# Order of the first block product and the low-rank pass in each token group, across the PE, ACT, DVE and DMA streams

A Trainium2 kernel in raw Bass, reviewed for correctness before it was run.

## The reference

~~~python
import numpy as np
import jax
import jax.numpy as jnp
def _softmax(x, axis=-1):
    return jax.nn.softmax(x, axis=axis)
def _gelu(x):
    return jax.nn.gelu(x, approximate=True)
def _silu(x):
    return jax.nn.silu(x)
def _sigmoid(x):
    return jax.nn.sigmoid(x)
def _layernorm(x, axis=-1, eps=1e-05):
    m = jnp.mean(x, axis=axis, keepdims=True)
    v = jnp.var(x, axis=axis, keepdims=True)
    return (x - m) / jnp.sqrt(v + eps)
def _scatter_add(tgt, idx, src, axis=0):
    return tgt.at[idx].add(src)
def _segment_sum(src, seg, n):
    return jax.ops.segment_sum(src, seg, n)
kernel_name = 'mk_cond_resid_d4_seqx_r4_27de65'
def setup_inputs(seed: int=0):
    np.random.seed(seed)
    _w = jnp.asarray
    def _rec_inputs():
        import jax
        import jax.numpy as jnp
        _rk = jax.random.key(seed)
        x = -0.000125 + 0.9999 * jax.random.normal(jax.random.fold_in(_rk, 1), (8, 256, 1024), jnp.float32)
        _lenS = 256 - jax.random.randint(jax.random.fold_in(_rk, 7), (8,), 0, max(1, 256 // 4) + 1, jnp.int32)
        _lenS2 = 256 - jax.random.randint(jax.random.fold_in(_rk, 8), (8,), 0, max(1, 256 // 4) + 1, jnp.int32)
        condB_codebook = -0.0625 + 0.715345 * jax.random.normal(jax.random.fold_in(_rk, 11), (8,), jnp.float32)
        itok_B_0_7 = jax.random.randint(jax.random.fold_in(_rk, 12), (8,), 0, 8, jnp.int32)
        itok_B_0_23 = jax.random.randint(jax.random.fold_in(_rk, 13), (8,), 0, 24, jnp.int32)
        itok_B_0_15 = jax.random.randint(jax.random.fold_in(_rk, 14), (8,), 0, 16, jnp.int32)
        return (x, condB_codebook, itok_B_0_7, itok_B_0_23, itok_B_0_15)
    x, condB_codebook, itok_B_0_7, itok_B_0_23, itok_B_0_15 = _rec_inputs()
    def _L0_cond_setup():
        import jax, jax.numpy as jnp
        import numpy as np
        GROUP = 128
        LORA_ALPHA = 32.0
        LORA_RANK = 64
        key = jax.random.key(seed)
        k1, k2, k3, k4 = jax.random.split(key, 4)
        O, I = (1024, 1024)
        x = jax.random.normal(k1, (4, 512, I), dtype=jnp.float32)
        weight = jax.random.normal(k2, (O, I), dtype=jnp.float32) * 0.02
        wg = weight.reshape(O, I // GROUP, GROUP)
        scale_log = jnp.log(jnp.clip(jnp.max(jnp.abs(wg), axis=2, keepdims=True), 1e-05))
        codebook = jnp.array([-1.0, -0.25, 0.0, 1.0], dtype=jnp.float32)
        lora_A = jax.random.normal(k3, (LORA_RANK, I), dtype=jnp.float32) * 0.02
        lora_B = jax.random.normal(k4, (O, LORA_RANK), dtype=jnp.float32) * 0.02
        return {'x': x, 'weight': weight, 'scale_log': scale_log, 'codebook': codebook, 'lora_A': lora_A, 'lora_B': lora_B}
    _L0_cond_all = _L0_cond_setup()
    _L0_cond_in = {k: v for k, v in _L0_cond_all.items() if k in ('weight', 'scale_log', 'lora_A', 'lora_B')}
    del _L0_cond_all
    def _L1_cond_setup():
        import jax, jax.numpy as jnp
        import numpy as np
        TOP_K = 2
        LANG_BIAS = 5.0
        SCALING = 32.0 / 16.0
        LANGUAGE_PAD_ID = -1
        key = jax.random.key(seed)
        ks = jax.random.split(key, 6)
        B, T, D, O, E, R = (4, 512, 1024, 1024, 8, 16)
        x = jax.random.normal(ks[0], (B, T, D), dtype=jnp.float32)
        language_ids = jax.random.randint(ks[1], (B,), 0, E).astype(jnp.int64)
        W = jax.random.normal(ks[2], (O, D), dtype=jnp.float32) * (1.0 / np.sqrt(D))
        Wr = jax.random.normal(ks[3], (E, D), dtype=jnp.float32) * (1.0 / np.sqrt(D))
        A = jax.random.normal(ks[4], (E, R, D), dtype=jnp.float32) * (1.0 / np.sqrt(D))
        Bm = jax.random.normal(ks[5], (O, R), dtype=jnp.float32) * 0.0
        Bm = jnp.broadcast_to(Bm, (E, O, R)) + jax.random.normal(ks[5], (E, O, R), dtype=jnp.float32) * 0.02
        return {'x': x, 'language_ids': language_ids, 'W': W, 'Wr': Wr, 'A': A, 'B': Bm}
    _L1_cond_all = _L1_cond_setup()
    _L1_cond_in = {k: v for k, v in _L1_cond_all.items() if k in ('W', 'Wr', 'A', 'B')}
    del _L1_cond_all
    def _L2_cond_setup():
        import jax, jax.numpy as jnp
        import numpy as np
        R = 16
        ALPHA = 32
        SCALING = ALPHA / R
        SLOTS = 32
        IN_F = 1024
        OUT_F = 1024
        B, T = (8, 256)
        key = jax.random.key(seed)
        k1, k2, k3, k4, k5, k6 = jax.random.split(key, 6)
        x = jax.random.normal(k1, (B, T, IN_F), dtype=jnp.float32)
        adapter_mapping = jax.random.randint(k2, (B,), 0, SLOTS, dtype=jnp.int32)
        W = jax.random.normal(k3, (OUT_F, IN_F), dtype=jnp.float32) * 0.02
        b = jax.random.normal(k4, (OUT_F,), dtype=jnp.float32) * 0.02
        lora_As = jax.random.normal(k5, (SLOTS, IN_F, R), dtype=jnp.float32) * 0.02
        lora_Bs = jax.random.normal(k6, (SLOTS, R, OUT_F), dtype=jnp.float32) * 0.02
        return {'x': x, 'adapter_mapping': adapter_mapping, 'W': W, 'b': b, 'lora_As': lora_As, 'lora_Bs': lora_Bs}
    _L2_cond_all = _L2_cond_setup()
    _L2_cond_in = {k: v for k, v in _L2_cond_all.items() if k in ('W', 'b', 'lora_As', 'lora_Bs')}
    del _L2_cond_all
    def _L3_cond_setup():
        import jax, jax.numpy as jnp
        import numpy as np
        MAX_LORAS = 16
        IN, OUT = (1024, 1024)
        B, S = (8, 512)
        key = jax.random.key(seed)
        k1, k2, k3 = jax.random.split(key, 3)
        x = jax.random.normal(k1, (B, S, IN), dtype=jnp.float32)
        adapter_ids = jax.random.randint(k2, (B,), 0, MAX_LORAS)
        weight = jax.random.normal(k3, (MAX_LORAS, OUT, IN), dtype=jnp.float32) * 0.02
        return {'x': x, 'adapter_ids': adapter_ids, 'weight': weight}
    _L3_cond_all = _L3_cond_setup()
    _L3_cond_in = {k: v for k, v in _L3_cond_all.items() if k in ('weight',)}
    del _L3_cond_all
    return {'x': x, 'condB_codebook': condB_codebook, 'itok_B_0_7': itok_B_0_7, 'itok_B_0_23': itok_B_0_23, 'itok_B_0_15': itok_B_0_15, 'L0_cond_weight': _L0_cond_in['weight'], 'L0_cond_scale_log': _L0_cond_in['scale_log'], 'L0_cond_lora_A': _L0_cond_in['lora_A'], 'L0_cond_lora_B': _L0_cond_in['lora_B'], 'L1_cond_W': _L1_cond_in['W'], 'L1_cond_Wr': _L1_cond_in['Wr'], 'L1_cond_A': _L1_cond_in['A'], 'L1_cond_B': _L1_cond_in['B'], 'L2_cond_W': _L2_cond_in['W'], 'L2_cond_b': _L2_cond_in['b'], 'L2_cond_lora_As': _L2_cond_in['lora_As'], 'L2_cond_lora_Bs': _L2_cond_in['lora_Bs'], 'L3_cond_weight': _L3_cond_in['weight']}
def reference(x, condB_codebook, itok_B_0_7, itok_B_0_23, itok_B_0_15, L0_cond_weight, L0_cond_scale_log, L0_cond_lora_A, L0_cond_lora_B, L1_cond_W, L1_cond_Wr, L1_cond_A, L1_cond_B, L2_cond_W, L2_cond_b, L2_cond_lora_As, L2_cond_lora_Bs, L3_cond_weight):
    import jax
    import jax.numpy as jnp
    def _L0_cond_ref(x, weight, scale_log, codebook, lora_A, lora_B):
        import jax, jax.numpy as jnp
        import numpy as np
        GROUP = 128
        LORA_ALPHA = 32.0
        LORA_RANK = 64
        O, I = weight.shape
        lora_delta = lora_B @ lora_A * (LORA_ALPHA / LORA_RANK)
        cb = codebook / jnp.clip(jnp.max(jnp.abs(codebook)), 1e-08)
        scale = jnp.exp(scale_log)
        wg = (weight + lora_delta).reshape(O, I // GROUP, GROUP)
        normalized = wg / scale
        thresholds = (cb[:-1] + cb[1:]) * 0.5
        idx = jnp.searchsorted(thresholds, normalized, side='left')
        quantized = cb[idx]
        w = jax.lax.stop_gradient(quantized - normalized) + normalized
        w_q = (w * scale).reshape(O, I)
        w_eff = w_q + lora_delta
        return x @ w_eff.T
    def _L1_cond_ref(x, language_ids, W, Wr, A, B):
        import jax, jax.numpy as jnp
        import numpy as np
        TOP_K = 2
        LANG_BIAS = 5.0
        SCALING = 32.0 / 16.0
        LANGUAGE_PAD_ID = -1
        base = jnp.einsum('btd,od->bto', x, W)
        E = Wr.shape[0]
        logits = jnp.einsum('btd,ed->bte', x.astype(jnp.float32), Wr.astype(jnp.float32))
        expert_targets = language_ids
        valid = expert_targets >= 0
        tgt = jnp.where(valid, expert_targets, 0)
        bias = jax.nn.one_hot(tgt, E, dtype=logits.dtype) * LANG_BIAS
        bias = jnp.where(valid[:, None], bias, 0.0)
        logits = logits + bias[:, None, :]
        topw, topi = jax.lax.top_k(logits, TOP_K)
        weights = jax.nn.softmax(topw, axis=-1)
        gates = jnp.sum(jax.nn.one_hot(topi, E, dtype=weights.dtype) * weights[..., None], axis=-2)
        gates = gates.astype(x.dtype)
        h = jnp.einsum('btd,erd->bter', x, A)
        lora_out = jnp.einsum('bter,bte,eor->bto', h, gates, B)
        return base + SCALING * lora_out
    def _L2_cond_ref(x, adapter_mapping, W, b, lora_As, lora_Bs):
        import jax, jax.numpy as jnp
        import numpy as np
        R = 16
        ALPHA = 32
        SCALING = ALPHA / R
        SLOTS = 32
        IN_F = 1024
        OUT_F = 1024
        B, T = (8, 256)
        base_out = jnp.einsum('bti,oi->bto', x, W) + b
        A = lora_As[adapter_mapping]
        Bm = lora_Bs[adapter_mapping]
        lora_h = jnp.einsum('bti,bir->btr', x, A)
        lora_out = jnp.einsum('btr,bro->bto', lora_h, Bm)
        return base_out + lora_out * SCALING
    def _L3_cond_ref(x, adapter_ids, weight):
        import jax, jax.numpy as jnp
        import numpy as np
        MAX_LORAS = 16
        IN, OUT = (1024, 1024)
        B, S = (8, 512)
        w = weight[adapter_ids]
        return jnp.einsum('bsi,boi->bso', x, w)
    x = x + _L0_cond_ref(x, L0_cond_weight, L0_cond_scale_log, condB_codebook, L0_cond_lora_A, L0_cond_lora_B)
    x = x + _L1_cond_ref(x, itok_B_0_7, L1_cond_W, L1_cond_Wr, L1_cond_A, L1_cond_B)
    x = x + _L2_cond_ref(x, itok_B_0_23, L2_cond_W, L2_cond_b, L2_cond_lora_As, L2_cond_lora_Bs)
    x = x + _L3_cond_ref(x, itok_B_0_15, L3_cond_weight)
    return x
_drawn_inputs = setup_inputs
def setup_inputs(seed=0):
    import zlib
    import numpy as np
    out = dict(_drawn_inputs(seed))
    spreads = {}
    factors = {'L1_cond_Wr': 3.97, 'L2_cond_b': 7.196}
    for name, (base, spread) in spreads.items():
        noise = np.random.default_rng([zlib.crc32(name.encode()), seed]).standard_normal(out[name].shape)
        drawn = base * np.exp(spread * noise) if base else spread * noise
        out[name] = jnp.asarray(drawn.astype(out[name].dtype))
    for name, factor in factors.items():
        out[name] = (out[name] * factor).astype(out[name].dtype)
    return out
~~~

## The kernel before

This version passed the check below.

Parts that the change does not touch are left out, as marked.

~~~python
from contextlib import ExitStack
import concourse.bass as bass
from concourse import mybir
F32 = mybir.dt.float32
F32R = mybir.dt.float32r
I32 = mybir.dt.int32
ALU = mybir.AluOpType
ACT = mybir.ActivationFunctionType
AX_X = mybir.AxisListType.X
P = 128
D = 1024
KT = D // P
NB = 8
TB = 256
TG = 512
G = NB * TB // TG
NE = 8
R1 = 16
ER = NE * R1
R0 = 64
R2 = 16
NL = 8
U0 = D
A0 = U0 + NB * R2
EC = A0 + ER + NE
EW = EC + R2 + 8
ES = EC + 8
TW = ER + NE + R2
SLOT = [7 if i == 1 else 3 + i // 2 if i % 2 else i // 2 for i in range(NB)]
TILE_AT = [A0, A0 - R2]
A_AT, WR_AT, NOW_AT = [0, R2], [ER, R2 + ER], [ER + NE, 0]
LEFT = [(0, 384), (384, 512), (896, 256)]
RIGHT = [(0, 384), (384, 512), (896, 392)]
assert sum(LEFT[2]) == A0 and sum(RIGHT[2]) == EC
CHUNK_OF = [0, 0, 0, 1, 1, 1, 1, 2]
W2_ORDER = [(2, 3, 1, 0), (0, 1, 2, 3), (0,)]
RAW = 4
WARM_UP = (8, 1, 1)
DVE_DIAG = 1
LEVELS = NL - 1
PAIRS = KT // 2
ROUNDS = LEVELS + 5
CHUNKS = ([(0, m, c) for c in range(3) for m in range(2)] + [(0, m, c) for m in range(2, KT) for c in range(3)]
          + [(1, m, c) for m in range(KT) for c in ((2, 0, 1) if m == KT - 1 else (0, 1, 2))])
N1 = 3 * KT
TILE_DONE = [max(n for n, (s, m, _) in enumerate(CHUNKS) if (s, m) == divmod(i, KT)) + 1 for i in range(2 * KT)]
HALF_K, TB2 = KT // 2, TB
E_OPS = ["A11", "S1", "S2", "S4", "S3", "A12", "A22"]
X_OPS = ["B11", "B12", "B21", "B22", "T1", "T2", "T3", "T4"]
PRODUCTS = [("A11", "B11", 0), ("S1", "T1", 2), ("S2", "T2", 0), ("S4", "B22", 2), ("S3", "T3", 0), ("A12", "B21", 4),
            ("A22", "T4", 0)]
NP = len(PRODUCTS)
BR_AFTER = {2: 1, 4: 2}
BR_BANK = [1, 4, 1]
CHUNK_BANK = [0, 2, 3, 5, 0, 2] + [(n + 3) % 6 for n in range(6, 2 * N1)]
LORA_EARLY = [0, 1, 4, 5, 2, 3, 6, 7]
LORA_AFTER = {8: 8, 9: 9, 11: 10, 12: 11, 15: 12, 16: 13, 18: 14, 19: 15}
ROUNDS_FIRST = 8
ROUNDS_IN = {2: 5, 3: 4, 4: 5, 5: 4, 6: 4, 7: 0, 8: 2, 9: 5, 10: 5, 11: 5, 12: 1}
# ... lines 60 to 106 left out
def build(nc, x, cb, lang, id2, id3, w0, scale_log, lora_a, lora_bt, w1, wrt, at, bcat,
          w2t, b, las, lbs, w3t, y):
    plan = phase1_plan()
    with ExitStack() as ctx:
        def sb(name, shape, dt):
            return ctx.enter_context(nc.sbuf_tensor(name, shape, dt))
        def sem(name):
            return ctx.enter_context(nc.semaphore(name))
        with ExitStack() as whole:
            def place(name, shape):
                return whole.enter_context(nc.sbuf_tensor(name, shape, F32))
# ... lines 118 to 154 left out
        ps = ctx.enter_context(nc.psum_tensor("ps", [P, 8, 512], F32))
# ... lines 156 to 165 left out
        x_lo = {op: lo_slot(x_both, i) for i, op in enumerate(X_OPS)}
        x_hi = {"B11": lo_slot(x_pair, 0), "B12": lo_slot(x_pair, 1), "B21": pair_slot(ring_hi, 0),
                "B22": pair_slot(ring_lo, 0), "T1": pair_slot(ring_hi, 1), "T2": pair_slot(ring_lo, 1)}
        x_hi["T3"], x_hi["T4"] = x_hi["B12"], x_hi["T1"]
# ... lines 170 to 172 left out
        x3_lo = [[x3_block(mid, 4096, o, j) for j in range(2)] for o in range(2)]
        x3_sum = [[x3_block(mid_w, 4096, o, j) for j in range(2)] for o in range(2)]
        weight = [[e_lo_w[:, 4 * k:4 * k + 4, 512 * o:512 * (o + 1)] for k in range(2)] for o in range(2)]
        slot_hi = [e_hi[:, 4 * i:4 * i + 4, 0:512] for i in range(2)]
# ... lines 177 to 180 left out
        s3_whole = tmp[:, :, :]
        e_whole = {"A11": weight[0][0], "S1": s1_whole, "S2": s2_whole, "S4": s4_whole, "S3": s3_whole,
                   "A12": weight[0][1], "A22": weight[1][1]}
        w3_ring_hi = [e_hi[:, 4 + i, 0:512] for i in range(4)]
# ... lines 185 to 267 left out
        op_lo = sem("op_lo")
        prod = sem("prod")
        c_copy = sem("c_copy")
        c_sum = sem("c_sum")
# ... lines 272 to 278 left out
        bs_done = sem("bs_done")
        t_done = sem("t_done")
        gate = sem("gate")
        e_exp = sem("e_exp")
# ... lines 283 to 304 left out
        SET_END, BIAS_END = 19, 4
        HALF = [slice(0, 512), slice(512, D)]
        Y_BANKS = [[4, 0, 5, 1], [6, 2, 7, 3]]
        W3_CREDIT, BS_CREDIT = 2 * RAW, 2
        GATE_STEPS, GATE_DV = 21, 14
# ... lines 310 to 329 left out
        def _(sp):
# ... lines 331 to 351 left out
                load_bcat(kk)
            load_w1(1)
            for kk in range(4):
                load_w2(sp, 1, kk)
            load_lora_a(sp, 1)
            sp.dma_start(scl[:, :, :], scale_log).then_inc(s_scale, 16)
            sp.dma_start(cbt[:, 0, :], cb.rearrange("(o n) -> o n", o=1).to_broadcast([P, NL])
                         ).then_inc(s_scale, 16)
            load_w2(sp, 2, 0)
            sp.dma_start(ids_sb[0:1, 0, :], id2.rearrange("(o n) -> o n", o=1)).then_inc(s_ids, 16)
            sp.dma_start(ids_sb[0:1, 1, :], id3.rearrange("(o n) -> o n", o=1)).then_inc(s_ids, 16)
            load_w0(0)
            load_w0(1)
            sp.wait_ge(s_ids, 32)
            for i in range(NB):
                a = sp.value_load(ids_sb[0:1, 0, i:i + 1], min_val=0, max_val=las.shape[0] - 1)
                sp.dma_start(as_raw[:, SLOT[i] * P:(SLOT[i] + 1) * P],
                             las[bass.ds(a, 1)].rearrange("a p c -> p (a c)")).then_inc(s_as, 16)
            load_w1(2)
            sp.dma_start(a_raw, at.rearrange("p (k t) -> p k t", t=P)).then_inc(s_a, 16)
            load_w0(2)
            load_w0(3)
            sp.dma_start(wr_raw[:, :, :], wrt).then_inc(s_a, 16)
            sp.dma_start(lang_i[:, :], lang.rearrange("(o n) -> o n", o=1).to_broadcast([P, NB])
                         ).then_inc(s_small, 16)
            sp.dma_start(bias_col[:, :], b).then_inc(s_small, 16)
            for m in range(3, KT):
                load_w1(m)
                if m == 3:
                    sp.wait_ge(as_lo, 1)
                    load_w0(4)
                if m == 4:
                    sp.wait_ge(a_lo, 2)
                    load_w0(5)
            for m in (6, 7):
                sp.wait_ge(ring_down, m + 1)
                load_w0(m)
            def load_x(g, op):
                i = X_OPS.index(op)
                if g == 0:
                    sp.wait_ge(ring_down, KT + i + 1)
                elif op == "B12":
                    sp.wait_ge(t_done, g)
                else:
                    sp.wait_ge(prod, NP * (g - 1) + {"B11": 1, "B22": 4, "B21": 6}[op])
                k, j = divmod(i, 2)
                sp.dma_start(x_whole[op], x[g:g + 1].rearrange("g p (k t) -> p (g k) t", t=TG)
                             [:, 4 * k:4 * k + 4, TB2 * j:TB2 * (j + 1)]).then_inc(s_x[op], 16)
            def load_w3(g, j, k):
                slot = k % RAW
                a = sp.value_load(ids_sb[0:1, 1, 2 * g + j:2 * g + j + 1], min_val=0,
                                  max_val=w3t.shape[0] - 1)
                sp.wait_ge(w3_lo, 2 * (16 * g + 8 * j + k + 1))
                sp.dma_start(raw[:, slot, :], w3t[bass.ds(a, 1), k * P:(k + 1) * P, :]
                             .rearrange("a p c -> p (a c)")).then_inc(s_w3[slot], 16)
            def load_bs(g):
                for j in range(2):
                    a = sp.value_load(ids_sb[0:1, 0, 2 * g + j:2 * g + j + 1], min_val=0,
                                      max_val=lbs.shape[0] - 1)
                    sp.wait_ge(bs_done, 2 * (g + 1))
                    for c in range(3):
                        sp.dma_start(bs_raw[32 * c + R2 * j:32 * c + R2 * (j + 1), :],
                                     lbs[bass.ds(a, 1)].rearrange("a r c -> (a r) c")).then_inc(s_bs, 16)
            def group(g, last):
                for k in range(RAW):
                    load_w3(g, 0, k)
                load_bs(g)
                if not last:
                    for op in ("B11", "B12", "B22", "B21"):
                        load_x(g + 1, op)
                for k in range(RAW, KT):
                    load_w3(g, 0, k)
                for k in range(KT):
                    load_w3(g, 1, k)
            for op in X_OPS[:4]:
                load_x(0, op)
            for g in range(G):
                group(g, g == G - 1)
            sp.wait_ge(y_odd, 1)
            sp.dma_start(y[4 * G - 1:4 * G, :, 0:512].rearrange("t p c -> p (t c)"), tmp[:, 1, :]).then_inc(y_out[1], 16)
            sp.wait_ge(y_odd, 3)
            sp.dma_start(y[4 * G - 1:4 * G, :, 768:D].rearrange("t p c -> p (t c)"), tmp[:, 3, 256:512]
                         ).then_inc(y_end, 16)
        @block.gpsimd
        def _(pool):
            pool.memset(ident[:, :], 0.0).then_inc(s_ident, 1)
            pool.iota(iota_i[:, :], pattern=[[1, NE]], base=0, channel_multiplier=0).then_inc(s_iota, 1)
            pool.wait_ge(s_ident, 1)
            pool.affine_select(out=ident[:, :], in_=ident[:, :], compare_op=ALU.not_equal, fill=1.0, base=0,
                               pattern=[[-1, P]], channel_multiplier=1).then_inc(s_ident, 1)
            for j in range(2):
# ... lines 443 to 491 left out
            pool.wait_ge(e2_down, 4)
            now(0, True)
            pool.wait_ge(q_dve, step_of(PAIRS - 1, ROUNDS - 1, 1))
            pool.memset(h2_tok[:, :, :], 0.0).then_inc(h2_clear, 1)
# ... lines 496 to 498 left out
        def _(act):
# ... lines 500 to 539 left out
            def split_x(g, op):
                i = X_OPS.index(op)
                if i < 4:
                    if g:
                        act.wait_ge(prod, NP * g)
                    elif i >= 2:
                        act.wait_ge(chunk_mm, TILE_DONE[2 * KT - 2])
                    act.wait_ge(s_x[op], 16 * (g + 1))
                else:
                    act.wait_ge(t_add, 4 * g + {"T1": 1, "T3": 2, "T2": 3, "T4": 4}[op])
                    if op == "T3":
                        act.wait_ge(t_done, g + 1)
                    elif op == "T4":
                        act.wait_ge(prod, NP * g + 2)
                    elif g == 0:
                        act.wait_ge(chunk_mm, 2 * N1)
                act.activation(x_hi[op], x_whole[op], ACT.Copy).then_inc(x_hi_done, 1)
            def split_weight(g, op):
                i = E_OPS.index(op)
                if op in ("S1", "S2", "S4", "S3"):
                    act.wait_ge(e_add, 4 * g + {"S1": 1, "S2": 2, "S4": 3, "S3": 4}[op])
                if i >= 2:
                    act.wait_ge(prod, NP * g + i - 1)
                elif i == 0 and g:
                    act.wait_ge(prod, NP * g)
                elif i == 0:
                    act.wait_ge(chunk_mm, 2 * N1)
# ... lines 567 to 569 left out
            for item in plan:
# ... lines 571 to 633 left out
                    split_x(0, X_OPS[item[1]])
                elif what == "a11":
                    split_weight(0, "A11")
            def split_w3(g, j, k):
                act.wait_ge(w3_diag, 16 * g + 8 * j + k + 1)
                n = 2 * g + j
                for h in range(2):
                    old = 2 * k + h - 4
                    if old >= 0:
                        act.wait_ge(ring_free, (2 * KT - 2) * n + old + 1)
                    elif j == 0:
                        act.wait_ge(prod, NP * g + 6)
                    elif old < -2:
                        act.wait_ge(ring_free, (2 * KT - 2) * n + old + 3)
                    else:
                        act.wait_ge(y_mm, 4 * (n - 1) + 2 * (old + 3))
                    act.activation(w3_ring_hi[(2 * k + h) % 4], raw[:, k % RAW, h * 512:(h + 1) * 512],
                                   ACT.Copy).then_inc(w3_hi, 1)
            def y_evac(g, j, i):
                n = 8 * g + 4 * j + i
                h, t = divmod(i, 2)
                act.wait_ge(y_mm, n + 1)
                if n >= 4:
                    act.wait_ge(y_out[i], 16 * (2 * g + j))
                act.activation(tmp[:, i, :], ps[:, Y_BANKS[j][2 * t + h], :], ACT.Copy).then_inc(y_free, 1)
                act.wait_ge(y_free, n + 1)
                act.dma_start(y[4 * g + 2 * j + t:4 * g + 2 * j + t + 1, :, h * 512:(h + 1) * 512]
                              .rearrange("t p c -> p (t c)"), tmp[:, i, :]).then_inc(y_out[i], 16)
            def y_last(i):
                h, t = divmod(i, 2)
                act.wait_ge(y_mm, 8 * G - 4 + i + 1)
                act.wait_ge(y_out[i], 16 * (2 * G - 1))
                act.activation(tmp[:, i, :], ps[:, Y_BANKS[1][2 * t + h], :], ACT.Copy).then_inc(y_even, 1)
                act.wait_ge(y_even, h + 1)
                act.dma_start(y[4 * G - 2 + t:4 * G - 1 + t, :, h * 512:(h + 1) * 512]
                              .rearrange("t p c -> p (t c)"), tmp[:, i, :]).then_inc(y_out[i], 16)
            def keep(bank, to, at):
                for m in range(4):
                    ins = act.activation(to[:, m, :], ps[:, bank + m // 2, TB2 * (m % 2):TB2 * (m % 2 + 1)], ACT.Identity,
                                         bias=bias_col[:, at + m:at + m + 1])
                ins.then_inc(c_copy, 1)
            def split_x3(o, j):
                act.activation(x3_hi[o][j], x3_sum[o][j], ACT.Copy).then_inc(x3_hi_done, 1)
            def group(g, last):
                split_weight(g, "S1")
                act.wait_ge(t_done, g + 1)
                act.activation(tok, ps[:, 4:8, TW:2 * TW], ACT.Copy).then_inc(part_done, 1)
                split_x(g, "T3")
                split_weight(g, "S2")
                act.wait_ge(prod, NP * g + 1)
                keep(0, x3_sum[0][0], 0)
                act.wait_ge(s_bs, 96 * (g + 1))
                for h in range(2):
                    act.activation(bs_half[h], bs_raw[:, h * 512:(h + 1) * 512], ACT.Copy).then_inc(bs_hi1, 1)
                split_weight(g, "S4")
                act.wait_ge(prod, NP * g + 2)
                keep(2, x3_sum[1][1], 4)
                split_x(g, "T4")
                split_weight(g, "S3")
                act.wait_ge(prod, NP * g + 3)
                keep(0, x3_sum[0][1], 0)
                act.wait_ge(tok_done, g + 1)
                act.wait_ge(h2_clear, 1)
                for j in range(2):
                    act.activation(h2_tok[:, 2 * j:2 * j + 2, R2 * j:R2 * (j + 1)],
                                   tok[:, 2 * j:2 * j + 2, NOW_AT[j]:NOW_AT[j] + R2], ACT.Copy).then_inc(h2_tok_done, 1)
                act.wait_ge(gate, GATE_STEPS * g + GATE_DV)
                act.activation(gw[:, 1, :], gw[:, 0, :], ACT.Exp).then_inc(e_exp, 1)
                split_weight(g, "A12")
                split_weight(g, "A22")
                act.wait_ge(gt_mm, g + 1)
                act.activation(gt_hi, ps[:, 7, :], ACT.Copy).then_inc(gt_hi_done, 1)
                for t in range(4):
                    act.activation(h2_sum[:, t * P:(t + 1) * P], ps[32 * t:32 * (t + 1), 6, 0:P], ACT.Copy, scale=2.0
                                   ).then_inc(h2_turned, 1)
                act.wait_ge(h2_summed, 2 * (g + 1))
                for i in range(2):
                    act.activation(h2_k[32 * i:32 * (i + 1), :], h2_sum, ACT.Copy).then_inc(h2_hi_done, 1)
                split_w3(g, 0, 0)
                split_w3(g, 0, 1)
                act.wait_ge(c_sum, 4 * g + 2)
                split_x3(0, 0)
                act.wait_ge(gate_mm, 4 * g + 2)
                keep(0, x3_sum[1][0], 4)
                act.wait_ge(c_copy, 4 * g + 4)
                split_x3(1, 0)
                act.wait_ge(c_sum, 4 * g + 3)
                split_x3(0, 1)
                act.wait_ge(c_sum, 4 * g + 4)
                split_x3(1, 1)
                for k in range(2, KT):
                    split_w3(g, 0, k)
                    if k >= 4 and not last:
                        split_x(g + 1, X_OPS[k - 4])
                split_w3(g, 1, 0)
                for k in range(1, KT):
# ... lines 730 to 736 left out
                if not last:
                    split_weight(g + 1, "A11")
                for i in range(4):
                    if not last:
# ... lines 741 to 753 left out
        def _(dve):
# ... lines 755 to 836 left out
            def add_x(g):
                if g:
                    dve.wait_ge(prod, NP * g)
                else:
                    dve.wait_ge(ring_down, 2 * KT)
                dve.wait_ge(s_x["B11"], 16 * (g + 1))
                dve.wait_ge(s_x["B12"], 16 * (g + 1))
                dve.tensor_tensor(x_whole["T1"], x_whole["B12"], x_whole["B11"], ALU.subtract).then_inc(t_add, 1)
                dve.wait_ge(s_x["B22"], 16 * (g + 1))
                dve.tensor_tensor(x_whole["T3"], x_whole["B22"], x_whole["B12"], ALU.subtract).then_inc(t_add, 1)
# ... lines 847 to 852 left out
            def split_x(g, op):
                dve.wait_ge(x_hi_done, 8 * g + X_OPS.index(op) + 1)
                dve.wait_ge(t_add, 4 * g + 4)
                minus(x_lo[op], x_whole[op], x_hi[op]).then_inc(x_lo_done, 1)
            def split_weight(g, op):
                i = E_OPS.index(op)
                for h in range(2):
                    ks = slice(2 * h, 2 * h + 2)
                    dve.wait_ge(op_hi, 2 * NP * g + 2 * i + h + 1)
                    minus(slot_lo[i % 2][:, ks, :], e_whole[op][:, ks, :], slot_hi[i % 2][:, ks, :]).then_inc(op_lo, 1)
            n_w2 = n_e1 = n_e2 = 0
            for item in plan:
# ... lines 865 to 947 left out
                elif what == "a11":
                    split_weight(0, "A11")
            dve.wait_ge(chunk_out, 2 * N1)
            dve.sem_inc(bs_done, BS_CREDIT)
# ... lines 952 to 957 left out
            def gating(g):
# ... lines 959 to 972 left out
                    if i == 1:
                        step(dve.scalar_tensor_tensor(out=lg[:, :, :], in0=oh[:, 0, :, :], scalar=-3.0e38,
                                                      in1=lg[:, :, :], op0=ALU.mult, op1=ALU.add))
                    step(dve.tensor_reduce(mx[:, i, :], lg[:, :, :], AX_X, ALU.max))
                    step(dve.tensor_tensor(oh[:, 2, :, :], lg[:, :, :],
                                           mx[:, i, :].unsqueeze(2).to_broadcast([P, 4, NE]), ALU.is_equal))
                    step(dve.scalar_tensor_tensor(out=oh[:, 2, :, :], in0=oh[:, 2, :, :], scalar=-float(NE),
                                                  in1=io, op0=ALU.mult, op1=ALU.add))
                    step(dve.tensor_reduce(mx[:, 2 + i, :], oh[:, 2, :, :], AX_X, ALU.min))
                    step(dve.tensor_tensor(oh[:, i, :, :], oh[:, 2, :, :],
                                           mx[:, 2 + i, :].unsqueeze(2).to_broadcast([P, 4, NE]), ALU.is_equal))
                step(dve.tensor_tensor(gw[:, 0, :], mx[:, 1, :], mx[:, 0, :], ALU.subtract))
                assert n[0] == GATE_DV
                split_weight(g, "S3")
                dve.wait_ge(e_exp, g + 1)
                step(dve.tensor_scalar(gw[:, 2, :], gw[:, 1, :], 1.0, None, ALU.add))
                step(dve.reciprocal(gw[:, 3, :], gw[:, 2, :]))
                step(dve.tensor_scalar(gw[:, 4, :], gw[:, 3, :], 2.0, None, ALU.mult))
                step(dve.tensor_tensor(gw[:, 5, :], gw[:, 4, :], gw[:, 1, :], ALU.mult))
                for i in range(2):
                    step(dve.tensor_tensor(oh[:, i, :, :], oh[:, i, :, :],
                                           gw[:, 4 + i, :].unsqueeze(2).to_broadcast([P, 4, NE]), ALU.mult))
                step(dve.tensor_tensor(oh[:, 2, :, :], oh[:, 0, :, :], oh[:, 1, :, :], ALU.add))
                for j in range(2):
                    for t in range(2):
                        part = tok[:, 2 * j + t, A_AT[j]:A_AT[j] + ER].rearrange("p (e r) -> p e r", e=NE)
                        step_ins = dve.tensor_tensor(
                            part, part, oh[:, 2, 2 * j + t, :].unsqueeze(2).to_broadcast([P, NE, R1]), ALU.mult)
                        step_ins.then_inc(g_done, 1)
                assert n[0] == GATE_STEPS, n[0]
            def sum_block(bank, with_, to):
                return dve.tensor_tensor(to.rearrange("p (a k) t -> p a (k t)", a=2), ps[:, bank:bank + 2, :],
                                         with_.rearrange("p (a k) t -> p a (k t)", a=2), ALU.add).then_inc(c_sum, 1)
            def split_x3(g, n, o, j):
                dve.wait_ge(x3_hi_done, 4 * g + n + 1)
                minus(x3_lo[o][j], x3_sum[o][j], x3_hi[o][j]).then_inc(x3_done, 1)
            def group(g, last):
                if g:
                    dve.wait_ge(y_mm, 8 * g)
                dve.tensor_tensor(s1_whole, weight[1][0], weight[1][1], ALU.add).then_inc(e_add, 1)
                dve.wait_ge(e_add, 4 * g + 1)
                dve.tensor_tensor(s2_whole, s1_whole, weight[0][0], ALU.subtract).then_inc(e_add, 1)
                dve.wait_ge(e_add, 4 * g + 2)
                split_weight(g, "S1")
                dve.tensor_tensor(s4_whole, weight[0][1], s2_whole, ALU.subtract).then_inc(e_add, 1)
                split_x(g, "T3")
                split_weight(g, "S2")
                if g:
                    for i in range(4):
                        dve.wait_ge(y_out[i], 16 * 2 * g)
                dve.tensor_tensor(s3_whole, weight[0][0], weight[1][0], ALU.subtract).then_inc(e_add, 1)
                split_weight(g, "S4")
                gating(g)
                split_weight(g, "A12")
                for h in range(2):
                    dve.wait_ge(bs_hi1, 2 * g + h + 1)
                    v = bs_half[h][32:64, :]
                    minus(v, bs_raw[32:64, h * 512:(h + 1) * 512], v).then_inc(bs_done, 1)
                split_x(g, "T4")
                dve.wait_ge(prod, NP * g + 5)
                dve.wait_ge(c_copy, 4 * g + 2)
                sum_block(0, x3_sum[1][1], x3_sum[1][1])
                dve.wait_ge(gt_hi_done, g + 1)
                minus(gt_lo, ps[:, 7, :], gt_hi).then_inc(gt_done, 1)
                split_weight(g, "A22")
                dve.wait_ge(h2t_mm, g + 1)
                dve.wait_ge(h2_turned, 4 * (g + 1))
                for i in range(2):
                    dve.scalar_tensor_tensor(out=h2_sum, in0=ps[32 * i:32 * (i + 1), 6, :], scalar=2.0, in1=h2_sum,
                                             op0=ALU.mult, op1=ALU.add).then_inc(h2_summed, 1)
                    dve.wait_ge(h2_summed, 2 * g + i + 1)
                dve.wait_ge(h2_hi_done, 2 * (g + 1))
                minus(h2_k[64:96, :], h2_sum, h2_k[0:32, :]).then_inc(h2_done, 1)
                split_w3(g, 0, 0)
                split_w3(g, 0, 1)
                dve.wait_ge(gate_mm, 4 * g + 1)
                dve.wait_ge(c_copy, 4 * g + 1)
                sum_block(4, x3_sum[0][0], x3_sum[0][0])
                split_x3(g, 0, 0, 0)
                dve.wait_ge(gate_mm, 4 * g + 3)
                dve.wait_ge(c_copy, 4 * g + 3)
                sum_block(2, x3_sum[0][1], x3_sum[0][1])
                split_x3(g, 1, 1, 0)
                dve.wait_ge(gate_mm, 4 * g + 4)
                dve.wait_ge(c_sum, 4 * g + 1)
                sum_block(6, x3_sum[1][1], x3_sum[1][1])
                split_x3(g, 2, 0, 1)
                split_x3(g, 3, 1, 1)
                for k in range(2, KT):
                    split_w3(g, 0, k)
                    if k == 3 and not last:
                        add_x(g + 1)
# ... lines 1065 to 1072 left out
                if not last:
                    split_weight(g + 1, "A11")
                if last:
                    for i in (1, 3):
# ... lines 1077 to 1087 left out
        def _(pe):
# ... lines 1089 to 1092 left out
            def lora_pass(u, low):
                p, q = divmod(u, 4)
                a_cols = slice(2 * P * p, 2 * P * (p + 1))
                for i in range(2):
                    b_cols = slice((2 * q + i) * P, (2 * q + i + 1) * P)
                    ins = pe.matmul(ps[:, lora_bank(u), 2 * P * i:2 * P * (i + 1)], stack_b[:, b_cols],
                                    (stack_a, stack_al)[low][:, a_cols], start=not low and i == 0, stop=bool(low),
                                    skip_group_check=True)
                if low:
                    ins.then_inc(delta_mm, 1)
# ... lines 1103 to 1169 left out
            def warm_up(n):
                for _ in range(n):
                    pe.matmul(ps[:, 7, 0:P], ident[:, :], ident[:, :], start=True, stop=True)
            pe.wait_ge(s_ident, 4)
            warm_up(WARM_UP[0])
# ... lines 1175 to 1191 left out
            for n in range(1, 2 * N1):
# ... lines 1193 to 1195 left out
                if n in LORA_AFTER:
# ... lines 1197 to 1199 left out
                    lora(LORA_AFTER[n])
            def low_rank(g):
                pe.wait_ge(x_lo_done, 8 * g + 4)
                pe.wait_ge(now_ready, 6 * (g + 1))
# ... lines 1204 to 1206 left out
                for t in range(4):
# ... lines 1208 to 1211 left out
                    for k in range(KT):
                        block = f"B{k // 4 + 1}{t // 2 + 1}"
                        pe.matmul(ps[:, 4 + t, 0:TW], x_lo[block][:, k % 4, cols], e_hi[:, k, ecols],
                                  start=k == 0, stop=False, skip_group_check=True)
                        ins = pe.matmul(ps[:, 4 + t, 0:2 * TW].rearrange("p (h c) -> p h c", h=2),
                                        x_hi[block][:, k % 4, cols], e_both[:, k, :, ecols],
                                        start=False, stop=k == KT - 1, skip_group_check=True)
                ins.then_inc(t_done, 1)
            def tile_of(bank, m):
                return ps[:, bank + m // 2, TB2 * (m % 2):TB2 * (m % 2 + 1)]
            def block_product(g, i, start):
                e, xs, bank = PRODUCTS[i]
                s = i % 2
                pe.wait_ge(x_lo_done, 8 * g + max(4, X_OPS.index(xs) + 1))
                for k in range(4):
                    if k % 2 == 0:
                        pe.wait_ge(op_lo, 2 * NP * g + 2 * i + k // 2 + 1)
                    for m in range(4):
                        cols = slice(m * P, (m + 1) * P)
                        ins = product(tile_of(bank, m), (slot_hi[s][:, k, cols], slot_lo[s][:, k, cols]),
                                      (x_hi[xs][:, k, :], x_lo[xs][:, k, :]), start and k == 0 and m % 2 == 0, k == 3,
                                      skip_group_check=True)
                ins.then_inc(prod, 1)
            def gates(g, o, j, bank, start):
                ts = slice(TB2 * j, TB2 * (j + 1))
                for m in range(4):
                    cols = slice((4 * o + m) * P, (4 * o + m + 1) * P)
                    product(tile_of(bank, m), (br_hi[:, cols], br_lo[:, cols]), (gt_hi[:, ts], gt_lo[:, ts]),
                            start and m % 2 == 0, False, skip_group_check=True)
                    ins = pe.matmul(tile_of(bank, m), bs_half[o][:, m * P:(m + 1) * P], h2_k[:, ts],
                                    start=False, stop=True, skip_group_check=True)
                ins.then_inc(gate_mm, 1)
            def turn_h2(g):
                pe.wait_ge(h2_tok_done, 2 * (g + 1))
                pe.matmul(ps[:, 6, 0:P], h2_tok.rearrange("p t c -> p (t c)"), ident[:, :],
                          start=True, stop=True, is_transpose=True, skip_group_check=True)
            def turn_g(g):
                pe.wait_ge(g_done, 4 * (g + 1))
# ... lines 1250 to 1253 left out
            def h2_add(g):
                pe.wait_ge(gt_done, g + 1)
                pe.wait_ge(h2_turned, 4 * (g + 1))
                for j in range(2):
                    cols = slice(2 * j * P, 2 * (j + 1) * P)
                    pe.matmul(ps[0:64, 6, cols], br_now[:, j, :], gt_hi[:, cols], start=j == 0, stop=False,
                              skip_group_check=True)
                    ins = pe.matmul(ps[0:32, 6, cols], br_now[:, j, 0:2 * R2], gt_lo[:, cols], start=False, stop=True,
                                    skip_group_check=True)
                ins.then_inc(h2t_mm, 1)
            def y_product(g, j, last=False):
                banks = Y_BANKS[j]
                for k in range(KT):
                    if k % 4 == 0:
                        pe.wait_ge(x3_done, 4 * g + 2 * j + k // 4 + 1)
                    for h in range(2):
                        pe.wait_ge(w3_lo, W3_CREDIT + 32 * g + 16 * j + 2 * k + h + 1)
                        s4 = (2 * k + h) % 4
                        if k == 0 and j == 0:
                            if h == 0:
                                pe.wait_ge(c_sum, 4 * g + 2)
                            else:
                                pe.wait_ge(c_copy, 4 * g + 4)
                        elif k == 0:
                            pe.wait_ge(c_sum, 4 * g + 4 - h)
                        for t in range(2):
                            cols = slice(t * P, (t + 1) * P)
                            a = (x3_hi[k // 4][j][:, k % 4, cols], x3_lo[k // 4][j][:, k % 4, cols])
                            if last and (h, t) == (1, 1):
                                for i, half in enumerate((slice(0, 256), slice(256, 512))):
                                    if i == 1 and k == 0:
                                        pe.wait_ge(y_free, 8 * (G - 1) + 1)
                                    ins = product(ps[:, (banks[3], Y_BANKS[0][0])[i], 0:256], a,
                                                  (w3_ring_hi[s4][:, half], w3_ring_lo[s4][:, half]), k == 0, k == KT - 1,
                                                  skip_group_check=True)
                                    if k == KT - 1:
                                        ins.then_inc(y_mm, 1)
                                continue
                            ins = product(ps[:, banks[2 * t + h], :], a, (w3_ring_hi[s4], w3_ring_lo[s4]),
                                          k == 0, k == KT - 1, skip_group_check=True)
                            if k == KT - 1:
                                ins.then_inc(y_mm, 1)
                        if k < KT - 1:
                            ins.then_inc(ring_free, 1)
            def group(g, last=False):
                low_rank(g)
                if g:
                    pe.wait_ge(y_free, 8 * (g - 1) + 4)
                else:
                    pe.wait_ge(chunk_out, 2 * N1 - 1)
                block_product(g, 0, True)
                if g:
                    pe.wait_ge(y_free, 8 * g)
                else:
                    pe.wait_ge(chunk_out, 2 * N1)
                block_product(g, 1, True)
                pe.wait_ge(c_copy, 4 * g + 1)
                block_product(g, 2, False)
                pe.wait_ge(c_copy, 4 * g + 2)
                block_product(g, 3, False)
                pe.wait_ge(c_copy, 4 * g + 3)
                block_product(g, 4, False)
                turn_h2(g)
                turn_g(g)
                block_product(g, 5, True)
                h2_add(g)
                pe.wait_ge(c_sum, 4 * g + 1)
                block_product(g, 6, False)
                pe.wait_ge(h2_done, g + 1)
                pe.wait_ge(bs_done, BS_CREDIT + 2 * (g + 1))
                gates(g, 0, 0, 4, False)
                gates(g, 1, 0, 0, False)
                gates(g, 0, 1, 2, False)
                gates(g, 1, 1, 6, True)
                y_product(g, 0)
                y_product(g, 1, last)
            for g in range(G):
                group(g, g == G - 1)
def kernel(**inputs):
    import numpy as np
    import concourse.bacc as bacc
    from concourse import mybir as mb
    from concourse.bass_utils import run_bass_kernel_spmd
    a = {k: np.asarray(v) for k, v in inputs.items()}
    arrays = {
        "x_t": a["x"].reshape(G, TG, KT, P).transpose(0, 3, 2, 1).reshape(G, P, KT * TG),
        "codebook": a["condB_codebook"],
        "language": a["itok_B_0_7"],
        "adapter2": a["itok_B_0_23"],
        "adapter3": a["itok_B_0_15"],
        "w0": a["L0_cond_weight"],
        "scale_log": a["L0_cond_scale_log"].reshape(KT, P, NE).transpose(1, 0, 2),
        "lora_a": a["L0_cond_lora_A"],
        "lora_b_t": a["L0_cond_lora_B"].T,
        "w1": a["L1_cond_W"],
        "wr_t": a["L1_cond_Wr"].T.reshape(KT, P, NE).transpose(1, 0, 2),
# ... lines 1350 to 1359 left out
    aps = [nc.dram_tensor(k, v.shape, mb.dt.from_np(v.dtype), kind="ExternalInput").ap()
           for k, v in arrays.items()]
    y = nc.dram_tensor("y", (NB * TB // P, P, D), mb.dt.float32, kind="ExternalOutput").ap()
# ... lines 1363 to 1366 left out
~~~

## The change

From the second token group on, the tensor engine runs the first block product (A11 by B11) before the low-rank pass, so that matmuls can start once banks 0 and 1 are evacuated. The scalar and vector engines then split S2 ahead of T3, and the first `keep` copy comes before the copy of the low-rank partial sums. The DMA queue waits for both readers of B11 before it loads the next group's B11. The first group keeps its tensor-engine order, because there the banks are still being released by the weight phase.

~~~diff
--- before.py
+++ after.py
@@ -393,8 +393,10 @@
                 elif op == "B12":
                     sp.wait_ge(t_done, g)
                 else:
                     sp.wait_ge(prod, NP * (g - 1) + {"B11": 1, "B22": 4, "B21": 6}[op])
+                    if op == "B11":
+                        sp.wait_ge(t_done, g)
                 k, j = divmod(i, 2)
                 sp.dma_start(x_whole[op], x[g:g + 1].rearrange("g p (k t) -> p (g k) t", t=TG)
                              [:, 4 * k:4 * k + 4, TB2 * j:TB2 * (j + 1)]).then_inc(s_x[op], 16)
             def load_w3(g, j, k):
@@ -675,14 +677,14 @@
             def split_x3(o, j):
                 act.activation(x3_hi[o][j], x3_sum[o][j], ACT.Copy).then_inc(x3_hi_done, 1)
             def group(g, last):
                 split_weight(g, "S1")
+                split_weight(g, "S2")
+                act.wait_ge(prod, NP * g + 1)
+                keep(0, x3_sum[0][0], 0)
                 act.wait_ge(t_done, g + 1)
                 act.activation(tok, ps[:, 4:8, TW:2 * TW], ACT.Copy).then_inc(part_done, 1)
                 split_x(g, "T3")
-                split_weight(g, "S2")
-                act.wait_ge(prod, NP * g + 1)
-                keep(0, x3_sum[0][0], 0)
                 act.wait_ge(s_bs, 96 * (g + 1))
                 for h in range(2):
                     act.activation(bs_half[h], bs_raw[:, h * 512:(h + 1) * 512], ACT.Copy).then_inc(bs_hi1, 1)
                 split_weight(g, "S4")
@@ -1014,10 +1016,10 @@
                 dve.tensor_tensor(s2_whole, s1_whole, weight[0][0], ALU.subtract).then_inc(e_add, 1)
                 dve.wait_ge(e_add, 4 * g + 2)
                 split_weight(g, "S1")
                 dve.tensor_tensor(s4_whole, weight[0][1], s2_whole, ALU.subtract).then_inc(e_add, 1)
+                split_weight(g, "S2")
                 split_x(g, "T3")
-                split_weight(g, "S2")
                 if g:
                     for i in range(4):
                         dve.wait_ge(y_out[i], 16 * 2 * g)
                 dve.tensor_tensor(s3_whole, weight[0][0], weight[1][0], ALU.subtract).then_inc(e_add, 1)
@@ -1295,14 +1297,16 @@
                                 ins.then_inc(y_mm, 1)
                         if k < KT - 1:
                             ins.then_inc(ring_free, 1)
             def group(g, last=False):
-                low_rank(g)
                 if g:
                     pe.wait_ge(y_free, 8 * (g - 1) + 4)
+                    block_product(g, 0, True)
+                    low_rank(g)
                 else:
+                    low_rank(g)
                     pe.wait_ge(chunk_out, 2 * N1 - 1)
-                block_product(g, 0, True)
+                    block_product(g, 0, True)
                 if g:
                     pe.wait_ge(y_free, 8 * g)
                 else:
                     pe.wait_ge(chunk_out, 2 * N1)
~~~

## The check

The check is the build for the chip, then a run in the instruction-level simulator with its race detector on. The run must end, and the outputs must be finite and agree with the reference within bounds. The ways it can end:

A. it passes
B. a data race: two accesses to the same memory (SBUF, PSUM or DRAM) that nothing orders, a PSUM bank conflict among them
C. a semaphore race: a wait that different increments can meet, or an increment or clear that is not ordered with a wait and can change what the wait sees
D. deadlock or hang: instructions wait on each other for ever, whether the build finds the cycle, the simulator stops, or the run times out
E. NaN or inf turns up in an output or on the way
F. wrong values: finite, but they differ from the reference by more than the check allows
G. a read of memory that was never written or still holds another tile's data, or an access out of bounds
H. the build refuses the kernel: no space, an operand or instruction that the hardware rules do not allow, or a check of the builder such as low-precision accumulation
I. the chip stops the program with an error

## The review, before the run

The main change in meaning is that, for g ≥ 1, `prod` reaching 7g+1 no longer implies `t_done` reaching g+1. Every user of that implication has to be found.

**x reloads.** `minus(x_lo[op], x_whole[op], x_hi[op])` together with the load waits suggests that x_lo shares storage with x_whole.
- B11 is read by product 0 and by `low_rank`. `load_x(g+1, "B11")` waits for `prod` 7g+1 and now also for `t_done` g+1, so both readers are covered.
- B12 already waits for `t_done`. B22 and B21 wait for 7g+4 and 7g+6, which come after `low_rank` in PE order.

**x_hi reuse.** T3 overwrites B12's hi slot, and `split_x` still waits for `t_done` g+1. T4 overwrites T1's slot after 7g+2. Both are safe.

**PSUM.** Product 0 writes banks 0 and 1.
- The previous group's y tiles for j=0 leave banks 4, 5, 0, 1 in the order i=0..3. `y_free` 8(g-1)+4 therefore covers banks 0 and 1 exactly, and ACT alone makes these increments in order.
- `low_rank` writes banks 4 to 7, so it neither collides with `keep(0, ...)` nor clears the written-bits of banks 0 and 1 before product 2 accumulates there with start False.
- Product 2 still waits for `c_copy` 4g+1, and product 1 on banks 2 and 3 still waits for `y_free` 8g.

**Weight slots.** A11 and S2 use slot 0, S1 uses slot 1.
- S2's hi split waits for 7g+1, and DVE's lo split follows `op_hi`.
- S1 shares `e_hi[:, 4:8, 0:512]` with the w3 ring. It follows `e_add` 4g+1, which follows `y_mm` 8g.
- The earlier version already filled both slots while `low_rank` could run, so they do not overlap its operands.

**Early `keep(0, x3_sum[0][0])`.** For g ≥ 1 it can now run during `low_rank(g)`, so its target must not alias a `low_rank` operand.
- The lo blocks cannot alias it. B11 and B12 are reloaded while x3_sum is live, and B21 and B22 are needed by later products.
- B12's hi slot carries T3 until product 4. The hi slots of B21 and B22 are needed by products 5 and 3.
- B11's hi slot for the next group may be written once `ring_free` covers k=2, while k=3 still reads x3_lo[0][0]. The parent would have raced if they aliased.
- For g=0, PE order makes prod 1 imply t_done 1. `x_lo_done` 4 implies `t_add` 4, so no ordering is lost there.
- The target's previous reader, `y_product(g-1)`, precedes product 0 on PE.

**Deadlock, g ≥ 1.** Product 0 needs `x_lo_done` 8g+4 and `op_lo` 14g+1 and 14g+2.
- Both engines issue `split_weight(g + 1, "A11")` at the end of the previous group, before anything that needs this group's `t_done`.
- ACT's S2 waits for product 0, which no longer waits for `low_rank`.
- DVE's S2 wait for `op_hi` 14g+5 and 14g+6 comes before T3, and ACT produces S2 before T3, so the orders agree.
- SP's new wait needs only PE progress. `low_rank(g)` needs x blocks and `now_ready` that were requested earlier.

**Deadlock, g = 0.** PE runs `low_rank`, then product 0. ACT's S2 waits for prod 1, which needs no tok copy and no T3. There is no cycle.

**Counts.** No increment is added or removed. The order of `op_hi`, `op_lo`, `x_hi_done`, `x_lo_done` and `c_copy` within each semaphore is unchanged. Product 4 still waits for `x_lo_done` 8g+7.

**tok and gating.** The tok copy still waits for `t_done`. Banks 6 and 7 are next written by `turn_h2` and `turn_g`, behind `h2_tok_done` and `g_done`, and banks 4 and 5 by product 5, which comes after both in PE order.

**Numerics.** The operands and the accumulation order within each bank are the same.

**Least trusted place.** The gpsimd `now` helper is not shown. It rewrites adapter columns that `low_rank` reads. It would race if it took prod 7(g-1)+1 as proof that `low_rank` ended, whereas the visible code uses `t_done` for that. The bank waits hidden inside `low_rank` come second.

Chances: A 86%, B 7%, C 1%, D 3%, E 0.5%, F 1.5%, G 0.5%, H 0.4%, I 0.1%.

Forecast: A

## The result

The version passed the check. It also gave the right result on a Trainium2 chip.

## An earlier try

An earlier version of this change failed with a data race:

~~~text
RaceCondition: Single-core race (core 0)
WRITE(w0_w) without proper synchronization with prior op READ(x_both) which is PE instruction #2012, but this WRITE is only synchronized with PE instructions through #2011. The current op is SDMA packets on HWDGE queue of SP (qSPDynamicHW) engines 0,1,2,3,4,5,6,7,8,9,10,11,12,13,14,15 (#88 on engine 0).
Prior Instruction I-6476 :  PE Matmult wait:S[y_free]>=2 out=[dt.float32@ps_set+2048:[[4096, 128], [1, 152]]] in=[dt.float32r@e_both_set+1152:[[20992, 128], [1, 152]], dt.float32r@x_both_set:[[8192, 128], [1, 128]]] start_tensor_calc=True stop_tensor_calc=False tile_size=(128, 128) tile_position=(0, 0) 
Current Instruction I-634 :  SP DMACopy wait:S[prod]>=8 out=[dt.float32@w0_w_set:[[8192, 128], [256, 4], [1, 256]]] in=[dt.float32@x_t_set+1048576:[[4096, 128], [512, 4], [1, 256]]] queue=qSPDynamicHW mode=Copy oob_is_err=True cce_op=AluOpType.bypass single_packet=False ant_dge_precooked=True  update:S[s_x_B11]+=16
~~~

From that version to this one:

~~~diff
--- before.py
+++ after.py
@@ -388,18 +388,20 @@
                 load_w0(m)
             def load_x(g, op):
                 i = X_OPS.index(op)
                 if g == 0:
                     sp.wait_ge(ring_down, KT + i + 1)
                 elif op == "B12":
                     sp.wait_ge(t_done, g)
                 else:
                     sp.wait_ge(prod, NP * (g - 1) + {"B11": 1, "B22": 4, "B21": 6}[op])
+                    if op == "B11":
+                        sp.wait_ge(t_done, g)
                 k, j = divmod(i, 2)
                 sp.dma_start(x_whole[op], x[g:g + 1].rearrange("g p (k t) -> p (g k) t", t=TG)
                              [:, 4 * k:4 * k + 4, TB2 * j:TB2 * (j + 1)]).then_inc(s_x[op], 16)
             def load_w3(g, j, k):
                 slot = k % RAW
                 a = sp.value_load(ids_sb[0:1, 1, 2 * g + j:2 * g + j + 1], min_val=0,
                                   max_val=w3t.shape[0] - 1)
                 sp.wait_ge(w3_lo, 2 * (16 * g + 8 * j + k + 1))
                 sp.dma_start(raw[:, slot, :], w3t[bass.ds(a, 1), k * P:(k + 1) * P, :]
~~~

## Which parts matter

Each of these was run through the same check:

- the change without its part at lines 397 to 397 (from `k, j = divmod(i, 2)`) of the kernel before: failed with a data race ("RaceCondition: Single-core race (core 0) / WRITE(w0_w) without proper synchronization with prior op READ(x_both) which is PE instruction #2012, but this WRITE is only synchronized with PE instructions through #2011. The current op is SDMA packets on HWDGE queue of SP (qSPDynamicHW) engines 0,1,2,3,4,5,6,7,8,9,10,11,12,13,14,15 (#88 on engine 0). / Prior Instruction I-6476 :  PE Matmult wait:S[y_free]>=2 out=[dt.float32@ps_set+2048:[[4096, 128], [1, 152]]] in=[dt.float32r@e_both_set+1152:[[20992, 128], [1, 152]], dt.float32r@x_both_set:[[8192, 128], [1, 1")
- the change without its part at lines 679 to 679 (from `act.wait_ge(t_done, g + 1)`) of the kernel before: deadlocked ("DeadlockException: Deadlock detected! / simulate(): machine quiescent with 30 timeline(s) still parked — deadlock: /   core 0 I-1538: parked on SemWait { wait: SyncWait { sync_type: semaphore, id: 177, ant_name: Some("s_w3_0"), wait_mode: sem_ge_imm, wait_value: Some(32), wait_reg: None }, receive_overhead_ns: 35 }")
- the change without its part at lines 682 to 684 (from `split_weight(g, "S2")`) of the kernel before: failed with a data race ("RaceCondition: Single-core race (core 0) / WRITE(e_both) without proper synchronization with prior op WRITE(e_both) which is Activation instruction #183, but this WRITE is only synchronized with Activation instructions through #180. / Prior Instruction I-2091 : ACT Activation wait:S[prod]>=1 out=[dt.float32r@e_both_set:[[20992, 128], [2624, 2], [1, 512]]] in=[dt.float32@e_mid_w_set:[[10368, 128], [1, 1024]], 0, 1, 0] func=ActivationFunctionType.Copy  update:S[op_hi]++1")

## Why

The central effect is on one implication. From the second group on, PE runs `block_product(g, 0, True)` before `low_rank(g)`, so `prod` at 7g+1 no longer shows that the low-rank pass has ended. Each place that relied on it needs another order.

**B11 reload (decided by a run).** The earlier try lacked `if op == "B11":` with `sp.wait_ge(t_done, g)`. Its DMA waits for `prod>=8` and updates `s_x_B11`. Since 8 = 7·1+1, it is `load_x(2, "B11")`.

The prior read is a matmul into `ps_set+2048`, which is bank 4, 152 columns wide (TW), with start set. That fits the first matmul of `low_rank(1)`. PE was ordered through #2011 and the read is #2012, so the wait ended exactly where product 0 ends. The tool names the bytes `w0_w` for the write and `x_both` for the read, so the B11 load and the low block share storage.

The same race returns when only this part is left out. Group 0 keeps the old PE order, which is why `load_x(1, "B11")` was not the one reported.

**Other x reloads.** B12 already waits for `t_done`. B22 and B21 wait for 7(g-1)+4 and +6, and product 1 comes after `low_rank` on PE.

**T3's high half.** It overwrites B12's high half, which `low_rank` reads. `act.wait_ge(t_done, g + 1)` in `split_x` still holds it. The same wait also stands before the tok copy, ahead of `split_x(g, "T3")` in ACT's stream, so T3 is held twice.

**PSUM.** `Y_BANKS[0]` is evacuated in the order 4, 5, 0, 1, so `y_free` 8(g-1)+4 frees banks 0 and 1 for product 0. A wait for +3 would not cover the copy out of bank 1 (not run). `low_rank` uses banks 4 to 7, so product 0's partial sums stand.

**Weight slots.** The high slots use columns 0:512 of `e_hi`. `TILE_AT` is 1152 and 1136, and the trace shows a read at `e_both_set+1152`, so the adapter columns are disjoint from those. The low slots are in the left-out lines.

**The move on ACT.** With the insertion at 679 left out, ACT has no S2 split and one `keep` fewer. Counting the printed lines for g=0, `keep` brings `c_copy` only to 2 before A22.
- PE, after product 3 (`prod` 4) and before product 4, stands at `pe.wait_ge(c_copy, 4 * g + 3)`.
- ACT, in `split_weight(g, "A22")`, waits for `prod` 5. The next `keep` lies after that call.

So PE waits for ACT's third `keep`, and ACT waits for PE's product 4. The printed waiter wants `s_w3_0` at 32, the second load into raw slot 0. That is downstream of this cycle.

With the removal at 682–684 left out, ACT does S2 and the `keep` twice and makes extra increments. The tool reports a race on `e_both` against a copy that waits for `prod>=1`, the S2 split of group 0. The later writer is not printed, so how the order was lost is not settled.

**Not settled.** Those two runs show that the lines must be moved, not dropped or doubled. They do not show that the new ACT and DVE order is needed, since no run kept the whole old order beside the new PE order. Some waits inside `low_rank`, and those of `now`, are among the left-out lines. Beyond the `y_free>=2` in the trace, there is only the clean run with the race detector on for them.

## On a chip

This version also gave the right result on a Trainium2 chip, so the stated question of values is closed for that run. One correct chip run does not by itself show that every access is ordered; that rests on the race detector. The Trainium skill's PSUM page says that one group clearing another's written-bits in a shared bank and quadrant gives wrong numbers and no error, and here the code keeps product 0 in banks 0 and 1 and `low_rank` in banks 4 to 7.

## The review in hindsight

The forecast was right. The deciding step was to state the lost implication first ("`prod` reaching 7g+1 no longer implies `t_done` reaching g+1") and then list its users. That led to the B11 reload, the very place where the earlier try raced. The review also inferred from `minus(x_lo[op], x_whole[op], x_hi[op])` that the low block shares storage with the loaded block, and the trace confirms it.

One argument could be checked in part from the printed lines. "The earlier version already filled both slots while `low_rank` could run" leans on the parent passing. For the high slots the visible constants agree: columns 0:512 against 1152 and 1136 in `TILE_AT`. For the low slots, whose layout is left out, the review's argument is the one available.

The aliasing case for the early `keep` is likewise indirect, since the layout lines are left out. The place named as least trusted, `now`, showed no fault.

## What to carry to other kernels

When work on an in-order engine is reordered, list every wait elsewhere that used the old order as a proxy, and ask which reads a given count still covers. A DMA reload of a buffer with two PE readers needs waits that cover both. Here one missing `t_done` wait left a DMA write unordered with a read by the next matmul. When a block that signals is moved within an engine's stream, check that it stands exactly once: left out, it deadlocked, and doubled, it raced.
